# A change to a kernel

A Trainium2 kernel in raw Bass. Each change is traced through the code before it is run; then its result is given, and at the end why.

## The inputs

From the reference program:

~~~python
kernel_name = 'mk_seq_postln_d2_jaxref_r4_d88a14'
~~~

The reference program's inputs, by name, type and shape:

~~~text
L0_attn_x: float32 [4, 2048, 256]
L0_attn_Wq: float32 [256, 256]
L0_attn_bq: float32 [256]
L0_attn_Wk: float32 [256, 256]
L0_attn_bk: float32 [256]
L0_attn_Wv: float32 [256, 256]
L0_attn_bv: float32 [256]
L0_attn_Wo: float32 [256, 256]
L0_attn_bo: float32 [256]
L0_attn_orf: float32 [64, 16]
L0_ffn_w_gate: float32 [704, 256]
L0_ffn_w_up: float32 [704, 256]
L0_ffn_w_down: float32 [256, 704]
L1_attn_wq: float32 [256, 256]
L1_attn_wk_a: float32 [64, 256]
L1_attn_wk_b: float32 [256, 64]
L1_attn_wv_a: float32 [64, 256]
L1_attn_wv_b: float32 [256, 64]
L1_attn_wo: float32 [256, 256]
L1_ffn_w_router: float32 [256, 8]
L1_ffn_wi: float32 [8, 256, 1024]
L1_ffn_wo: float32 [8, 1024, 256]
~~~

## The kernel

This version passes the check below. Parts that the changes do not touch are left out, as marked.

~~~python
from contextlib import ExitStack
import numpy as np
import concourse.bass as bass
from concourse import mybir
F32 = mybir.dt.float32
BF16 = mybir.dt.bfloat16
I32 = mybir.dt.int32
U32 = mybir.dt.uint32
ALU = mybir.AluOpType
ACT = mybir.ActivationFunctionType
AX = mybir.AxisListType.X
P = 128
NT = 64
D = 256
CH = 16
EPS_LN = 1e-5
MAGIC = 1.5 * 2.0 ** 22
SLOTS = 2560
CAP = 160
ORDER = "MVMSSMBSMS"
class Done:
    def __init__(self, sem=None, value=None):
        self.sem, self.value, self.needed = sem, value, False
class Queue:
    def __init__(self, sem):
        self.sem, self.items = sem, []
    def do(self, fn):
        d = Done(self.sem)
        self.items.append((fn, d))
        return d
    def wait(self, *dones):
        for d in dones:
            if d is not None:
                d.needed = True
                self.items.append((None, d))
    def number(self):
        n = 0
        for fn, d in self.items:
            if fn is not None and d.needed and d.sem is self.sem:
                n += 1
                d.value = n
    def emit(self, eng):
        seen = {}
# ... lines 44 to 54 left out
class Dmas:
    def __init__(self, queue, sems):
        self.queue, self.sems, self.n, self.last = queue, sems, 0, [None] * len(sems)
    def start(self, fn):
        i = self.n % len(self.sems)
        self.n += 1
        v = 16
        if self.last[i] is not None:
            self.queue.wait(self.last[i])
            v = self.last[i].value + 16
        d = Done(self.sems[i], v)
        self.queue.items.append((fn, d))
        self.last[i] = d
        return d
    def drain(self):
        self.queue.wait(*self.last)
def build(nc, t):
    with ExitStack() as ctx:
        program(nc, t, ctx)
def program(nc, t, ctx):
    def sb(name, shape, dt=F32):
        return ctx.enter_context(nc.sbuf_tensor(name, shape, dt))
    def sem(name):
        return ctx.enter_context(nc.semaphore(name))
    def dram(name, shape, dt=F32):
        return nc.dram_tensor(name, shape, dt, kind="Internal").ap()
    PE, AC, VE, PO, SP = (Queue(sem(n)) for n in ("s_pe", "s_act", "s_dve", "s_pool", "s_sp"))
    dma = Dmas(SP, [sem(f"s_d{i}") for i in range(24)])
    pdma = Dmas(PO, [sem(f"s_g{i}") for i in range(16)])
    ps = ctx.enter_context(nc.psum_tensor("ps", [P, 4096], F32))
    bank = lambda i, n=1: ps[:, 512 * i:512 * (i + n)]
    ident = sb("identity", [P, P])
# ... lines 87 to 91 left out
    ARENA = 52200
    arena = sb("arena", [P, ARENA])
    X = arena[:, 0:NT * D].rearrange("p (a b) -> p a b", a=NT)
    L = sb("L", [P, 64, 8])[:, :, :]
    top = [NT * D]
    def take(shape, dt=F32):
        n = int(np.prod(shape[1:]))
        w = n if dt in (F32, I32, U32) else (n + 1) // 2
        w = (w + 7) // 8 * 8
        v = arena[:, top[0]:top[0] + w]
        top[0] += w
        assert top[0] <= ARENA, top[0]
        if dt != F32:
            v = v.bitcast(dt)
        v = v[:, 0:n]
        if len(shape) == 3:
            v = v.rearrange("p (a b) -> p a b", a=shape[1])
        elif len(shape) == 4:
            v = v.rearrange("p (a b c) -> p a b c", a=shape[1], b=shape[2])
        elif len(shape) == 5:
            v = v.rearrange("p (a b c d) -> p a b c d", a=shape[1], b=shape[2], c=shape[3])
        return v
    def load(dst, src):
        return dma.start(lambda e: e.dma_start(dst, src))
    def copy(q, dst, src):
        if q is AC:
            return AC.do(lambda e: e.activation(dst, src, ACT.Copy))
        return q.do(lambda e: e.tensor_copy(dst, src))
    def mm(out, a, b, start=True, stop=True, skip=False):
        return PE.do(lambda e: e.matmul(out, a, b, start=start, stop=stop, skip_group_check=skip))
    def tr(out, a, n=P):
        return PE.do(lambda e: e.transpose(out, a, ident[0:n, 0:n]))
    def tt(q, out, a, b, op):
        return q.do(lambda e: e.tensor_tensor(out, a, b, op))
    def ts(q, out, a, s1, s2, op0, op1=None):
        if op1 is None:
            return q.do(lambda e: e.tensor_scalar(out, a, s1, None, op0))
        return q.do(lambda e: e.tensor_scalar(out, a, s1, s2, op0, op1))
    def stt(out, a, s, b, op0, op1):
        return VE.do(lambda e: e.scalar_tensor_tensor(out=out, in0=a, scalar=s, in1=b, op0=op0, op1=op1))
    def red(out, a, op, **k):
        return VE.do(lambda e: e.tensor_reduce(out, a, AX, op, **k))
    def act(out, a, f, bias=0.0, scale=1.0):
        return AC.do(lambda e: e.activation(out, a, f, bias=bias, scale=scale))
    ready = {}
    ready["ident"] = load(ident[:, :], t["ident"])
    ready["nhalf"] = PO.do(lambda e: e.memset(nhalf[:, :], -0.5))
    ln_n = [0]
    def norm_stats(v, written):
        i = ln_n[0] % 8
        ln_n[0] += 1
        VE.wait(*written)
        for j in range(4):
            src = v[:, j, :]
            dst = stat[:, i, j, :]
            s = VE.do(lambda e, src=src, dst=dst: e.bn_stats(dst, src))
        VE.wait(s)
        for j in range(4):
            dst, src = mv[:, i, j, :], stat[:, i, j, :]
            a = VE.do(lambda e, src=src, dst=dst: e.bn_aggr(dst, src))
        PO.wait(a, ready["nhalf"])
        vp = ts(PO, vpe[:, i, :], mv[:, i, :, 1], EPS_LN, None, ALU.add)
        PO.wait(vp)
        r = tt(PO, rstd[:, i, :], vpe[:, i, :], nhalf[:, :], ALU.pow)
        return i, r
    def norm_apply(v, i, r, q=None):
        q = q or VE
        q.wait(r)
        d = []
        for j in range(4):
            dst = v[:, j, :]
            m, s = mv[:, i, j, 0:1], rstd[:, i, j:j + 1]
            d.append(q.do(lambda e, dst=dst, m=m, s=s: e.tensor_scalar(dst, dst, m, s, ALU.subtract, ALU.mult)))
        return d
    def quant(x, n, sc, rs, xn, c, done, split=True):
        b = n // 16
        blk = lambda v: v.rearrange("p (b k) -> p b k", k=16)
        wide = lambda v: v.unsqueeze(2).to_broadcast([P, b, 16])
        VE.wait(*done)
        d = red(rs, blk(x), ALU.max, apply_absolute_value=True)
        VE.wait(d)
        d = ts(VE, sc, rs, 1.0 / 6.0, 1e-12, ALU.mult, ALU.max)
        VE.wait(d)
        d = VE.do(lambda e: e.reciprocal(rs, sc))
        VE.wait(d)
        d = ts(VE, rs, rs, 1.0 - 2.0 ** -24, None, ALU.mult)
        VE.wait(d)
        d = tt(VE, blk(xn), blk(x), wide(rs), ALU.mult)
        VE.wait(d)
        d = ts(VE, c.bitcast(I32), xn.bitcast(I32), 0x7F800000, None, ALU.bitwise_and)
        VE.wait(d)
        d = ts(VE, c, c, 1.0, MAGIC, ALU.max, ALU.mult)
        q = PO if split else VE
        q.wait(d)
        d = tt(q, xn, xn, c, ALU.add)
        q.wait(d)
        d = tt(q, xn, xn, c, ALU.subtract)
        def rescale(q):
            q.wait(d)
            return tt(q, blk(xn), blk(xn), wide(sc), ALU.mult)
        return rescale
    wgT = take([P, 2, 704])
    wuT = take([P, 2, 704])
    wdT = take([P, 6, 256])
    mark0 = top[0]
    W = take([P, 1536])
    wxn, wc = take([P, 1536]), take([P, 1536])
    wsc, wrs = take([P, 96]), take([P, 96])
    last_tr = None
    evs = []
    zero = VE.do(lambda e: e.memset(W[:, :], 0.0))
    for name, dst in (("wg", wgT), ("wu", wuT), ("wd", wdT)):
        SP.wait(zero if name == "wg" else q)
        if name == "wd":
            d = [load(W[:, 0:1408].rearrange("p (a b) -> p a b", a=2), t["wd"].rearrange("(a p) b -> p a b", p=P))]
        else:
            d = [load(W[:, 0:1280].rearrange("p (a b) -> p a b", a=5), t[name][0:640, :].rearrange("(a p) b -> p a b", p=P)),
                 load(W[0:64, 1280:1536], t[name][640:704, :])]
        q = quant(W[:, :], 1536, wsc, wrs, wxn, wc, d + ([last_tr] if last_tr else []), split=False)(VE)
        PE.wait(q, ready["ident"])
        for a in range(6):
            if evs:
                PE.wait(evs[-2] if len(evs) > 1 else None)
            bk = bank(a % 2)
            n = 64 if a == 5 else P
            for kt in range(2):
                o = bk[0:n, kt * P:(kt + 1) * P] if name == "wd" else bk[:, kt * P:kt * P + n]
                src = wxn[:, kt * 704 + a * P:kt * 704 + a * P + n] if name == "wd" else wxn[0:n, a * 256 + kt * P:a * 256 + (kt + 1) * P]
                last_tr = PE.do(lambda e, o=o, src=src, k=(P if name == "wd" else n): e.transpose(o, src, ident[0:k, 0:k]))
            AC.wait(last_tr)
            if name == "wd":
                evs.append(copy(AC, dst[0:n, a, :], bk[0:n, 0:256]))
            else:
                evs.append(copy(AC, dst[:, :, a * P:a * P + n], bk[:, 0:256].rearrange("p (k n) -> p k n", k=2)[:, :, 0:n]))
    ready["w4"] = evs[-1]
    bfree = [[evs[-2]], [evs[-1]]] + [[] for _ in range(6)]
    top[0] = mark0
    SP.wait(last_tr)
    PO.wait(last_tr)
    VE.wait(last_tr)
    AC.wait(last_tr)
    WT = {n: take([P, 2, 256]) for n in "qkvo"}
    wl = {n: load(WT[n].rearrange("p a b -> p (a b)"), t[f"W{n}T"]) for n in "kvqo"}
    bqk = {n: take([P, 2]) for n in "qk"}
    bl = {n: load(bqk[n], t["b" + n]) for n in "qk"}
    bvo = {n: take([P, 256]) for n in "vo"}
    bl.update({n: load(bvo[n], t["b" + n]) for n in "vo"})
    Wblk, nblk = take([P, 512]), take([P, 512])
    nl = load(nblk, t["nblk"])
    z = VE.do(lambda e: e.memset(Wblk, 0.0))
    SP.wait(z)
    for h in range(8):
        load(Wblk[16 * h:16 * h + 16, 64 * h:64 * h + 64], t["orfT"])
    VE.wait(*dma.last)
    wb = ts(VE, Wblk, Wblk, 0.5, None, ALU.mult)
    kvV, kvD = take([P, 8, 32]), take([P, 8, 32])
    VE.do(lambda e: e.memset(kvV, 0.0))
    kz = VE.do(lambda e: e.memset(kvD, 0.0))
    xT = [take([P, 2, 512]) for _ in range(3)]
    qT = [take([P, 2, 512]) for _ in range(2)]
    q2 = [take([P, 2, 512]) for _ in range(2)]
    va = [take([P, 4, 8, 33]) for _ in range(2)]
    vz = [VE.do(lambda e, v=v: e.memset(v, 1.0)) for v in va]
    phi = [take([P, 1024]) for _ in range(3)]
    phq = [take([P, 4, 512]) for _ in range(2)]
    rB = take([P, 512])
    aT = [take([P, 2, 512]) for _ in range(2)]
    xl = []
    for C in range(CH):
        xl.append(load(X[:, 4 * C:4 * C + 4, :], t["x"][512 * C:512 * C + 512, :].rearrange("(a p) d -> p a d", p=P)))
    xo = []
    for C in range(CH):
        PO.wait(xl[C], bl["o"])
        v = X[:, 4 * C:4 * C + 4, :]
        xo.append(tt(PO, v, v, bvo["o"].unsqueeze(1).to_broadcast([P, 4, D]), ALU.add))
    xT_free = [[], [], []]
    qT_free, q2_free, va_free = [[], []], [[], []], [[], []]
    phi_free, phq_free, aT_free = [[], [], []], [[], []], [[], []]
    rB_free = []
    nx = [0]
    nq = [0]
    nphi = [0]
    def fetch(C):
        i = nx[0] % 3
        nx[0] += 1
        SP.wait(*xT_free[i])
        return i, load(xT[i].rearrange("p a b -> p (a b)"), t["xT"][C, :, :])
    def project(w, xi, xd):
        i = nq[0] % 2
        nq[0] += 1
        PE.wait(wl[w], xd)
        e = []
        for ht in range(2):
            PE.wait(*bfree[ht])
            for k in range(2):
                d = mm(bank(ht), WT[w][:, k, ht * P:(ht + 1) * P], xT[xi][:, k, :], k == 0, k == 1)
            AC.wait(d, bl[w], *qT_free[i])
            e.append(act(qT[i][:, ht, :], bank(ht), ACT.Identity, bias=bqk[w][:, ht:ht + 1]))
            bfree[ht] = [e[-1]]
        PO.wait(*e, *q2_free[i])
        s = tt(PO, q2[i], qT[i], qT[i], ALU.mult)
        return i, e, s, d
    order = []
    for b in range(4):
        order += [("k", 4 * b + c) for c in range(4)] + [("q", 4 * b + c) for c in range(4)]
    pend = [fetch(order[0][1]), fetch(order[1][1])]
    kv_free, kv_done = [], []
    final0 = []
    for n, (kind, C) in enumerate(order):
        if n + 2 < len(order):
            pass
        xi, xd = pend.pop(0)
        c = C % 4
        if kind == "k":
            i, e, s, last = project("k", xi, xd)
            ev = []
            for j in range(4):
                PE.wait(wl["v"], *bfree[6])
                for k in range(2):
                    d = mm(bank(6)[:, 0:256], xT[xi][:, k, j * P:(j + 1) * P], WT["v"][:, k, :], k == 0, k == 1)
                VE.wait(d, bl["v"], vz[i], *va_free[i])
                ev.append(tt(VE, va[i][:, j, :, 0:32], bank(6)[:, 0:256].rearrange("p (a b) -> p a b", a=8),
                             bvo["v"].rearrange("p (a b) -> p a b", a=8), ALU.add))
                bfree[6] = [ev[-1]]
            xT_free[xi] = [d]
            kvs = []
            def kv(j, f, pd):
                PE.wait(pd, ev[j])
                if c == 0 and j == 0:
                    PE.wait(*bfree[7])
                for p in range(8):
                    d = mm(bank(7)[:, 33 * p:33 * p + 33], phi[f][:, p * P:(p + 1) * P], va[i][:, j, p, :],
                           c == 0 and j == 0 and p == 0, c == 3 and j == 3, True)
                phi_free[f] = [d]
                return d
            prev = None
            for j in range(4):
                bb = 2 + 2 * (j % 2)
                PE.wait(*e, s, wb, nl, *bfree[bb])
                for ht in range(2):
                    mm(bank(bb + ht), qT[i][:, ht, j * P:(j + 1) * P], Wblk, True, False)
                    d = mm(bank(bb + ht), q2[i][:, ht, j * P:(j + 1) * P], nblk, False, True)
                f = nphi[0] % 3
                nphi[0] += 1
                AC.wait(d, *phi_free[f])
                a = act(phi[f], bank(bb, 2), ACT.Exp)
                bfree[bb] = [a]
                bfree[bb + 1] = [a]
                PO.wait(a)
                a = ts(PO, phi[f], phi[f], 1e-6, 0.125, ALU.add, ALU.mult)
                if prev:
                    kv(*prev)
                prev = (j, f, a)
            dk = kv(*prev)
            qT_free[i], q2_free[i], va_free[i] = [d], [d], [dk]
            if c == 3:
                VE.wait(dk, kz, *kv_free)
                src = bank(7)[:, 0:264].rearrange("p (a b) -> p a b", a=8)
                copy(VE, kvV[0:64, :, 0:16], src[0:64, :, 0:16])
                copy(VE, kvV[64:128, :, 16:32], src[64:128, :, 16:32])
                copy(VE, kvD[0:64, :, 0:16], src[0:64, :, 32:33].to_broadcast([64, 8, 16]))
                kvd = copy(VE, kvD[64:128, :, 16:32], src[64:128, :, 32:33].to_broadcast([64, 8, 16]))
                bfree[7] = [kvd]
        else:
            i, e, s, last = project("q", xi, xd)
            xT_free[xi] = [last]
            for ht in range(2):
                ds = []
                PE.wait(*e, s, wb, nl)
                for j in range(4):
                    PE.wait(*bfree[2 + j])
                    r = slice(32 * j, 32 * j + 32)
                    mm(bank(2 + j), Wblk[r, P * j:P * j + P], qT[i][r, ht, :], True, False)
                for j in range(4):
                    r = slice(32 * j, 32 * j + 32)
                    ds.append(mm(bank(2 + j), nblk[r, P * j:P * j + P], q2[i][r, ht, :], False, True))
                pq = phq[ht]
                adds = []
                for g in range(2):
                    AC.wait(ds[2 * g + 1], *phq_free[ht])
                    a = act(pq[:, 2 * g:2 * g + 2, :].rearrange("p a b -> p (a b)"), bank(2 + 2 * g, 2), ACT.Exp)
                    bfree[2 + 2 * g] = bfree[3 + 2 * g] = [a]
                    PO.wait(a)
                    v = pq[:, 2 * g:2 * g + 2, :]
                    adds.append(ts(PO, v, v, 1e-6, 0.125, ALU.add, ALU.mult))
                PE.wait(*adds, kvd, *bfree[6], *bfree[7])
                for j in range(4):
                    r = slice(32 * j, 32 * j + 32)
                    mm(bank(7)[r, :], kvD[:, 4 * ht + j, :], pq[:, j, :])
                d1 = PE.items[-1][1]
                for j in range(4):
                    r = slice(32 * j, 32 * j + 32)
                    d = mm(bank(6)[r, :], kvV[:, 4 * ht + j, :], pq[:, j, :])
                phq_free[ht] = [d]
                VE.wait(d1, *rB_free)
                a = VE.do(lambda e: e.reciprocal(rB, bank(7)))
                bfree[7] = [a]
                VE.wait(a, d, *aT_free[C % 2])
                at = tt(VE, aT[C % 2][:, ht, :], bank(6), rB, ALU.mult)
                bfree[6] = [at]
                rB_free = [at]
            kv_free = [d]
            qT_free[i], q2_free[i] = [ds[-1]], [ds[-1]]
            wr = []
            for j in range(4):
                bb = j % 2
                PE.wait(at, wl["o"], *bfree[bb])
                for k in range(2):
                    d = mm(bank(bb)[:, 0:256], aT[C % 2][:, k, j * P:(j + 1) * P], WT["o"][:, k, :], k == 0, k == 1)
                T = 4 * C + j
                VE.wait(d, xo[C])
                wr.append(tt(VE, X[:, T, :], bank(bb)[:, 0:256], X[:, T, :], ALU.add))
                bfree[bb] = [wr[-1]]
            aT_free[C % 2] = [d]
            xv = X[:, 4 * C:4 * C + 4, :]
            final0.append(norm_apply(xv, *norm_stats(xv, wr)))
        if n + 2 < len(order):
            pend.append(fetch(order[n + 2][1]))
    top[0] = mark0
    s0 = [PE.items[-1][1], final0[-1][-1], kvd]
    NB = 4
    xq = [take([P, 256]) for _ in range(NB)]
# ... lines 414 to 422 left out
    for q in (AC, VE, PO, PE):
        q.wait(*s0)
    xq_free, hn_free = [[] for _ in range(NB)], [[] for _ in range(NB)]
    xqT_free, hT_free = [[], []], [[], []]
    sg_free = [[], []]
    done1 = {}
    def quant_x(T):
        i = T % NB
        return quant(X[:, T, :], 256, xs[i][0], xs[i][1], xq[i], xc[i], final0[T // 4] + xq_free[i])(PO)
    def turn_x(T, xd):
        i, b = T % NB, T % 2
        PE.wait(xd, *bfree[6])
        for k in range(2):
            d = tr(bank(6)[:, k * P:(k + 1) * P], xq[i][:, k * P:(k + 1) * P])
        xq_free[i] = [d]
        AC.wait(d, *xqT_free[b])
        a = copy(AC, xqT[b], bank(6)[:, 0:256].rearrange("p (a b) -> p a b", a=2))
        bfree[6] = [a]
        return a
    def up(T, a):
        i, b = T % NB, T % 2
        PE.wait(a, ready["w4"])
        for w, b0 in ((wgT, 0), (wuT, 2)):
            PE.wait(*bfree[b0], *bfree[b0 + 1])
# ... lines 447 to 458 left out
        bfree[2] = bfree[3] = [h]
        sg_free[b] = [h]
        return h
    def quant_h(T, hd):
        i = T % NB
        return quant(hh[i], 704, hs[i][0], hs[i][1], hn[i], hc[i], [hd])
# ... lines 465 to 484 left out
    def down(T, turned):
        b = T % 2
        PE.wait(*turned, *bfree[7])
        for k in range(6):
            n = 64 if k == 5 else P
            d = mm(bank(7)[:, 0:256], hT[b][0:n, k, :], wdT[0:n, k, :], k == 0, k == 5)
        hT_free[b] = [d]
        VE.wait(d)
        w = tt(VE, X[:, T, :], bank(7)[:, 0:256], X[:, T, :], ALU.add)
        bfree[7] = [w]
        return w
# ... lines 496 to 500 left out
    late = []
    def settle(T0, xv, st):
        f = norm_apply(xv, *st)
        SP.wait(*f)
        stored1.append(load(x1d[P * T0:P * T0 + 512, :].rearrange("(a p) d -> p a d", p=P), xv))
        final1.append(f)
    xts, hts = {0: turn_x(0, xds[0])}, {}
    for T in range(NT + 3):
# ... lines 509 to 529 left out
    top[0] = 0
# ... lines 531 to 544 left out
    QS = take([P, 8, 2048], BF16)
    KS = take([P, 8, 2048], BF16)
    QM = take([P, 4, 2048], BF16)
    KM = take([P, 4, 2048], BF16)
    VA = [take([P, 16, 128]) for _ in range(2)]
# ... lines 550 to 584 left out
    bfree = [[wq_d], [wk_d]] + [[] for _ in range(6)]
    vst_free = [[VE.do(lambda e, v=v: e.memset(v, 1.0))] for v in vst]
    ones_d = VE.do(lambda e: e.memset(KS[96:98, :, :], 1.0))
    PBF = [[] for _ in range(8)]
# ... lines 589 to 595 left out
    def prep(b, bks):
        st, n = [], 0
        def nb():
            nonlocal n
            n += 1
            bb = bks[n % len(bks)]
            PE.wait(*bfree[bb])
            return bb
        for c in range(4):
            C = 4 * b + c
            SP.wait(*pf["xc"])
            xd = load(xc2, x1d[512 * C:512 * C + 512, :].rearrange("(a p) d -> p a d", p=P))
            yield
# ... lines 609 to 688 left out
    def fetch_max(n, i, free):
        b, g = groups[n]
        h = 4 * g + i
        SP.wait(*prepared[b], *free)
        return [load(m[r:r + 64, i, :], dr[b, 0:4, 16 * h:16 * h + 16, :])
                for m, dr in ((QM, qd), (KM, kd)) for r in (0, 64)]
# ... lines 695 to 741 left out
    def finish(b, w):
        at2 = at2s[b % 2]
        for q4 in range(4):
# ... lines 745 to 748 left out
            for j in range(4):
                T = 4 * q4 + j
# ... lines 751 to 794 left out
    def background():
        while bg:
            try:
                next(bg[0])
                return
            except StopIteration:
                bg.pop(0)
# ... lines 802 to 824 left out
        def values(st):
            qc, kt = steps[st]
            four = [exps.pop(0) for _ in range(4)]
            PE.wait(*[a for _, a in four])
            if kt == 0:
                PE.wait(*bfree[3])
            for i in range(4):
                d = mm(bank(3)[32 * i:32 * i + 32, :], VA[n % 2][:, kt, 32 * i:32 * i + 32], Pb[four[i][0]], kt == 0, kt == 15)
            for f, _ in four:
                PBF[f] = [d]
            return d
# ... lines 836 to 878 left out
    for _ in prep(0, [0, 1, 2, 3, 4]):
        pass
    mx = maxima()
    while 0 not in rows:
        next(mx)
    ld = {0: fetch_group(0)}
    for _ in range(16):
# ... lines 886 to 900 left out
    top[0] = 0
# ... lines 902 to 905 left out
    X = take([P, NT, D])
# ... lines 907 to 918 left out
    M = take([P, 16, 2, 32], BF16)
# ... lines 920 to 932 left out
    bfree = [[] for _ in range(8)]
# ... lines 934 to 995 left out
    for T in range(NT):
# ... lines 997 to 1008 left out
    wfree, hfree, xrfree, xrTfree, erfree = [[], []], [[], []], [[], []], [[], []], [[], []]
    SP.wait(zl)
    SEGS = [(0, 128), (128, 128), (256, 64)]
    wloads = {}
    def wload(e_):
        i = e_ % 2
        SP.wait(*wfree[i])
        wloads[e_] = [load(wi[i].rearrange("p a b -> p (a b)"), t["wi"][e_, :, :]),
                      load(wo[i].rearrange("p a b -> p (a b)"), t["wo2"][e_, :, :])]
    wload(0)
    wload(1)
    SP.wait(*disp)
    eod = []
    bfree = [[] for _ in range(8)]
    for b_ in range(4, 8):
        bfree[b_] = [c1]
    for e_ in range(8):
        i = e_ % 2
        SP.wait(*xrfree[i])
        base = 320 * e_
        d1 = [load(xr[i][:, 0:2, :], xin[base:base + 256, :].rearrange("(a p) d -> p a d", p=P)),
              load(xr[i][0:64, 2, :], xin[base + 256:base + 320, :])]
        PE.wait(*d1)
        for k in range(2):
            PE.wait(*bfree[k])
# ... lines 1034 to 1065 left out
        wfree[i] = [d]
        SP.wait(a)
        erfree[i] = [load(eo[base:base + 256, :].rearrange("(a p) d -> p a d", p=P), er[i][:, 0:2, :]),
                     load(eo[base + 256:base + 320, :], er[i][0:64, 2, :])]
# ... lines 1070 to 1075 left out
    wr = []
    outs = []
    VE.wait(*disp, *xld)
    for T in range(NT):
# ... lines 1080 to 1093 left out
        if T % 4 == 3:
            xv = X[:, T - 3:T + 1, :]
            f = norm_apply(xv, *norm_stats(xv, [w]))
            SP.wait(*f)
            outs.append(load(t["out"][P * (T - 3):P * (T + 1), :].rearrange("(a p) d -> p a d", p=P), X[:, T - 3:T + 1, :]))
    dma.drain()
# ... lines 1100 to 1104 left out
    def _(eng):
        PE.emit(eng)
    @block.scalar
    def _(eng):
        AC.emit(eng)
    @block.vector
    def _(eng):
        VE.emit(eng)
    @block.gpsimd
    def _(eng):
        PO.emit(eng)
    @block.sync
    def _(eng):
        SP.emit(eng)
def layout(inputs):
# ... lines 1120 to 1122 left out
    kt = lambda w, n: f(np.asarray(w).T.reshape(-1, P, n).transpose(1, 0, 2).reshape(P, -1))
# ... lines 1124 to 1141 left out
    c = np.zeros((P, 512), np.float32)
    for h in range(8):
        c[16 * h:16 * h + 16, 64 * h:64 * h + 64] = -0.125
    a["nblk"] = c
# ... lines 1146 to 1176 left out
def kernel(**inputs):
    import concourse.bacc as _bacc
    from concourse.bass_utils import run_bass_kernel_spmd as _run
    nc = _bacc.Bacc("TRN2", target_bir_lowering=False, num_devices=1)
    arrays = layout(inputs)
    t = {n: nc.dram_tensor("in_" + n, v.shape, mybir.dt.from_np(v.dtype), kind="ExternalInput").ap() for n, v in arrays.items()}
    t["out"] = nc.dram_tensor("out_y", (8192, D), F32, kind="ExternalOutput").ap()
    build(nc, t)
    r = _run(nc, [{"in_" + n: v for n, v in arrays.items()}], core_ids=[0])
    return r.results[0]["out_y"].reshape(4, 2048, D)
~~~

## The check

Each version is built for the chip and then run in the instruction-level simulator with its race detector on. The run must end, and the outputs must be finite and agree with the reference within bounds. A version can fail by a data race, a semaphore race, a deadlock, NaN or inf, wrong values, a read of memory that it has not written, or a refusal by the build. The simulator fills memory that was never written with NaN and refuses most reads of bytes that still belong to an earlier tile. The race detector takes semaphore waits and drains, with what follows from them, as order. Queue order serves between TensorE's matmuls and transposes, except in the row-tile case below; on another engine it does not order a compute instruction's write after an earlier compute instruction's read, whatever the distance. It also counts as data races, when nothing orders them, two engines on one PSUM bank and 32-partition quadrant, reads included; two matmuls from different row tiles of one tiling mode into one bank and quadrant; and two Pool instructions in which different Q7 cores both read or both write the same 16 partitions, the cores being counted from each operand's start partition. A wait on an engine's compute instruction covers its earlier compute instructions. Most reads of SBUF or PSUM bytes last written under another tensor's name are refused, padding included.

## Change 1, to the kernel above

~~~diff
--- before.py
+++ after.py
@@ -194,221 +194,304 @@
     wuT = take([P, 2, 704])
     wdT = take([P, 6, 256])
     mark0 = top[0]
-    W = take([P, 1536])
-    wxn, wc = take([P, 1536]), take([P, 1536])
-    wsc, wrs = take([P, 96]), take([P, 96])
-    last_tr = None
-    evs = []
-    zero = VE.do(lambda e: e.memset(W[:, :], 0.0))
-    for name, dst in (("wg", wgT), ("wu", wuT), ("wd", wdT)):
-        SP.wait(zero if name == "wg" else q)
-        if name == "wd":
-            d = [load(W[:, 0:1408].rearrange("p (a b) -> p a b", a=2), t["wd"].rearrange("(a p) b -> p a b", p=P))]
-        else:
-            d = [load(W[:, 0:1280].rearrange("p (a b) -> p a b", a=5), t[name][0:640, :].rearrange("(a p) b -> p a b", p=P)),
-                 load(W[0:64, 1280:1536], t[name][640:704, :])]
-        q = quant(W[:, :], 1536, wsc, wrs, wxn, wc, d + ([last_tr] if last_tr else []), split=False)(VE)
-        PE.wait(q, ready["ident"])
-        for a in range(6):
-            if evs:
-                PE.wait(evs[-2] if len(evs) > 1 else None)
-            bk = bank(a % 2)
-            n = 64 if a == 5 else P
-            for kt in range(2):
-                o = bk[0:n, kt * P:(kt + 1) * P] if name == "wd" else bk[:, kt * P:kt * P + n]
-                src = wxn[:, kt * 704 + a * P:kt * 704 + a * P + n] if name == "wd" else wxn[0:n, a * 256 + kt * P:a * 256 + (kt + 1) * P]
-                last_tr = PE.do(lambda e, o=o, src=src, k=(P if name == "wd" else n): e.transpose(o, src, ident[0:k, 0:k]))
-            AC.wait(last_tr)
+    bfree = [[] for _ in range(8)]
+    tmpw = NT * D - 8192
+    W, wxn, wc = (arena[:, tmpw + 1536 * i:tmpw + 1536 * i + 1536] for i in range(3))
+    wsc, wrs = (arena[:, tmpw + 4608 + 96 * i:tmpw + 4704 + 96 * i] for i in range(2))
+    def weights():
+        zero = VE.do(lambda e: e.memset(W, 0.0))
+        last = q = None
+        for name, dst in (("wg", wgT), ("wu", wuT), ("wd", wdT)):
+            SP.wait(zero if name == "wg" else q)
             if name == "wd":
-                evs.append(copy(AC, dst[0:n, a, :], bk[0:n, 0:256]))
+                d = [load(W[:, 0:1408].rearrange("p (a b) -> p a b", a=2), t["wd"].rearrange("(a p) b -> p a b", p=P))]
             else:
-                evs.append(copy(AC, dst[:, :, a * P:a * P + n], bk[:, 0:256].rearrange("p (k n) -> p k n", k=2)[:, :, 0:n]))
-    ready["w4"] = evs[-1]
-    bfree = [[evs[-2]], [evs[-1]]] + [[] for _ in range(6)]
-    top[0] = mark0
-    SP.wait(last_tr)
-    PO.wait(last_tr)
-    VE.wait(last_tr)
-    AC.wait(last_tr)
+                d = [load(W[:, 0:1280].rearrange("p (a b) -> p a b", a=5), t[name][0:640, :].rearrange("(a p) b -> p a b", p=P)),
+                     load(W[0:64, 1280:1536], t[name][640:704, :])]
+            yield
+            q = quant(W, 1536, wsc, wrs, wxn, wc, d + [last])(PO)
+            yield
+            yield
+            for a in range(6):
+                PE.wait(q, ready["ident"], *bfree[7])
+                bk = bank(7)
+                n = 64 if a == 5 else P
+                for kt in range(2):
+                    o = bk[0:n, kt * P:(kt + 1) * P] if name == "wd" else bk[:, kt * P:kt * P + n]
+                    src = wxn[:, kt * 704 + a * P:kt * 704 + a * P + n] if name == "wd" else wxn[0:n, a * 256 + kt * P:a * 256 + (kt + 1) * P]
+                    last = PE.do(lambda e, o=o, src=src, k=(P if name == "wd" else n): e.transpose(o, src, ident[0:k, 0:k]))
+                AC.wait(last)
+                if name == "wd":
+                    w = copy(AC, dst[0:n, a, :], bk[0:n, 0:256])
+                else:
+                    w = copy(AC, dst[:, :, a * P:a * P + n], bk[:, 0:256].rearrange("p (k n) -> p k n", k=2)[:, :, 0:n])
+                bfree[7] = [w]
+                yield
+        ready["w4"] = w
+        ready["w4_turned"] = last
     WT = {n: take([P, 2, 256]) for n in "qkvo"}
-    wl = {n: load(WT[n].rearrange("p a b -> p (a b)"), t[f"W{n}T"]) for n in "kvqo"}
     bqk = {n: take([P, 2]) for n in "qk"}
-    bl = {n: load(bqk[n], t["b" + n]) for n in "qk"}
     bvo = {n: take([P, 256]) for n in "vo"}
-    bl.update({n: load(bvo[n], t["b" + n]) for n in "vo"})
-    Wblk, nblk = take([P, 512]), take([P, 512])
-    nl = load(nblk, t["nblk"])
-    z = VE.do(lambda e: e.memset(Wblk, 0.0))
-    SP.wait(z)
-    for h in range(8):
-        load(Wblk[16 * h:16 * h + 16, 64 * h:64 * h + 64], t["orfT"])
-    VE.wait(*dma.last)
-    wb = ts(VE, Wblk, Wblk, 0.5, None, ALU.mult)
-    kvV, kvD = take([P, 8, 32]), take([P, 8, 32])
-    VE.do(lambda e: e.memset(kvV, 0.0))
-    kz = VE.do(lambda e: e.memset(kvD, 0.0))
-    xT = [take([P, 2, 512]) for _ in range(3)]
+    Wblk = take([P, 512])
+    n8 = take([P, 8])
+    nq = take([P, 2, 96])
+    selq = take([P, 8, P], BF16)
+    kvS = take([P, 256])
+    kvV = [take([P, 8, 32]) for _ in range(2)]
+    kvD = [take([P, 8, 32]) for _ in range(2)]
+    xk = [take([P, 2, 512]) for _ in range(2)]
+    xq_ = [take([P, 2, 512]) for _ in range(2)]
+    kT = [take([P, 2, 512]) for _ in range(2)]
+    k2 = [take([P, 2, 512]) for _ in range(2)]
     qT = [take([P, 2, 512]) for _ in range(2)]
-    q2 = [take([P, 2, 512]) for _ in range(2)]
-    va = [take([P, 4, 8, 33]) for _ in range(2)]
-    vz = [VE.do(lambda e, v=v: e.memset(v, 1.0)) for v in va]
+    q2 = take([P, 2, 512])
+    va = [take([P, 4, 16, 32]) for _ in range(2)]
+    ns = [take([P, 4, 16]) for _ in range(2)]
     phi = [take([P, 1024]) for _ in range(3)]
     phq = [take([P, 4, 512]) for _ in range(2)]
     rB = take([P, 512])
+    stk = take([P, 512], BF16)
+    m2 = take([P, 512], BF16)
+    sr = take([P, 512])
     aT = [take([P, 2, 512]) for _ in range(2)]
-    xl = []
-    for C in range(CH):
-        xl.append(load(X[:, 4 * C:4 * C + 4, :], t["x"][512 * C:512 * C + 512, :].rearrange("(a p) d -> p a d", p=P)))
-    xo = []
-    for C in range(CH):
-        PO.wait(xl[C], bl["o"])
+    def fetch(C, buf, free):
+        SP.wait(*free)
+        return load(buf.rearrange("p a b -> p (a b)"), t["xT"][C, :, :])
+    wl, bl = {}, {}
+    wl["k"] = load(WT["k"].rearrange("p a b -> p (a b)"), t["WkT"])
+    xkd = [fetch(0, xk[0], []), fetch(1, xk[1], [])]
+    bl["k"] = load(bqk["k"], t["bk"])
+    wl["v"] = load(WT["v"].rearrange("p a b -> p (a b)"), t["WvT"])
+    bl["v"] = load(bvo["v"], t["bv"])
+    cl = [load(n8, t["n8"]), load(nq.rearrange("p a b -> p (a b)"), t["nq"])]
+    z = VE.do(lambda e: e.memset(Wblk, 0.0))
+    SP.wait(z)
+    ol = [load(Wblk[16 * h:16 * h + 16, 64 * h:64 * h + 64], t["orfT"]) for h in range(8)]
+    VE.wait(*ol)
+    wb = ts(VE, Wblk, Wblk, 0.5, None, ALU.mult)
+    va_free = [[VE.do(lambda e, v=v: e.memset(v, 1.0))] for v in va]
+    for v in kvV + kvD:
+        kz = PO.do(lambda e, v=v: e.memset(v, 0.0))
+    for n in "qo":
+        wl[n] = load(WT[n].rearrange("p a b -> p (a b)"), t[f"W{n}T"])
+    bl["q"] = load(bqk["q"], t["bq"])
+    bl["o"] = load(bvo["o"], t["bo"])
+    sl = load(phq[0][0:96, 0:2, :].rearrange("p a b -> p (a b)"), t["selq"])
+    PO.wait(sl)
+    sq = copy(PO, selq[0:96].rearrange("p a b -> p (a b)"), phq[0][0:96, 0:2, :].rearrange("p a b -> p (a b)"))
+    xo = {}
+    def residual(C):
+        x = load(X[:, 4 * C:4 * C + 4, :], t["x"][512 * C:512 * C + 512, :].rearrange("(a p) d -> p a d", p=P))
+        PO.wait(x, bl["o"])
         v = X[:, 4 * C:4 * C + 4, :]
-        xo.append(tt(PO, v, v, bvo["o"].unsqueeze(1).to_broadcast([P, 4, D]), ALU.add))
-    xT_free = [[], [], []]
-    qT_free, q2_free, va_free = [[], []], [[], []], [[], []]
-    phi_free, phq_free, aT_free = [[], [], []], [[], []], [[], []]
-    rB_free = []
-    nx = [0]
-    nq = [0]
+        xo[C] = tt(PO, v, v, bvo["o"].unsqueeze(1).to_broadcast([P, 4, D]), ALU.add)
+    fr = {n: [[], []] for n in ("xk", "xq", "kT", "k2", "qT", "ns", "aT", "kv")}
+    fr.update({n: [] for n in ("q2", "rB", "stk", "sr", "kvS")})
+    fr["phi"] = [[], [], []]
+    fr["phq"] = [[sq], []]
     nphi = [0]
-    def fetch(C):
-        i = nx[0] % 3
-        nx[0] += 1
-        SP.wait(*xT_free[i])
-        return i, load(xT[i].rearrange("p a b -> p (a b)"), t["xT"][C, :, :])
-    def project(w, xi, xd):
-        i = nq[0] % 2
-        nq[0] += 1
-        PE.wait(wl[w], xd)
-        e = []
-        for ht in range(2):
-            PE.wait(*bfree[ht])
-            for k in range(2):
-                d = mm(bank(ht), WT[w][:, k, ht * P:(ht + 1) * P], xT[xi][:, k, :], k == 0, k == 1)
-            AC.wait(d, bl[w], *qT_free[i])
-            e.append(act(qT[i][:, ht, :], bank(ht), ACT.Identity, bias=bqk[w][:, ht:ht + 1]))
-            bfree[ht] = [e[-1]]
-        PO.wait(*e, *q2_free[i])
-        s = tt(PO, q2[i], qT[i], qT[i], ALU.mult)
-        return i, e, s, d
-    order = []
-    for b in range(4):
-        order += [("k", 4 * b + c) for c in range(4)] + [("q", 4 * b + c) for c in range(4)]
-    pend = [fetch(order[0][1]), fetch(order[1][1])]
-    kv_free, kv_done = [], []
-    final0 = []
-    for n, (kind, C) in enumerate(order):
-        if n + 2 < len(order):
-            pass
-        xi, xd = pend.pop(0)
-        c = C % 4
-        if kind == "k":
-            i, e, s, last = project("k", xi, xd)
-            ev = []
+    kvd = {}
+    final0 = [None] * CH
+    def keys(b):
+        pend = None
+        def products(f, i, j, pd, vd, first):
+            PE.wait(pd, vd)
+            if first:
+                PE.wait(*bfree[3])
+            for G in range(4):
+                for k in range(4):
+                    h = 8 * (G // 2) + 2 * k + G % 2
+                    d = mm(bank(3)[32 * k:32 * k + 32, 64 * G:64 * G + 64], va[i][:, j, h, :], phi[f][:, 64 * h:64 * h + 64],
+                           first and G == 0, False, True)
+            fr["phi"][f] = [d]
+            return d
+        for c in range(4):
+            C = 4 * b + c
+            i = C % 2
+            e = []
+            for ht in range(2):
+                PE.wait(wl["k"], xkd[i], *bfree[0])
+                for k in range(2):
+                    d = mm(bank(0), WT["k"][:, k, ht * P:(ht + 1) * P], xk[i][:, k, :], k == 0, k == 1)
+                AC.wait(d, bl["k"], *fr["kT"][i])
+                e.append(act(kT[i][:, ht, :], bank(0), ACT.Identity, bias=bqk["k"][:, ht:ht + 1]))
+                bfree[0] = [e[-1]]
+                PO.wait(e[-1], *fr["k2"][i])
+                s = tt(PO, k2[i][:, ht, :], kT[i][:, ht, :], kT[i][:, ht, :], ALU.mult)
+                yield
+            for g in range(2):
+                PE.wait(wl["v"], *bfree[0])
+                for j in (0, 1):
+                    for k in range(2):
+                        d = mm(bank(0)[:, 256 * j:256 * j + 256], xk[i][:, k, (2 * g + j) * P:(2 * g + j + 1) * P], WT["v"][:, k, :], k == 0, k == 1)
+                VE.wait(d, bl["v"], *va_free[i])
+                for j in (0, 1):
+                    vd = tt(VE, va[i][:, 2 * g + j, :, 0:16], bank(0)[:, 256 * j:256 * j + 256].rearrange("p (a b) -> p a b", a=16),
+                            bvo["v"].rearrange("p (a b) -> p a b", a=16), ALU.add)
+                bfree[0] = [vd]
+                yield
+            fr["xk"][i] = [d]
+            if C + 2 < CH:
+                xkd[i] = fetch(C + 2, xk[i], fr["xk"][i])
+            PE.wait(s, *cl, *bfree[0])
             for j in range(4):
-                PE.wait(wl["v"], *bfree[6])
-                for k in range(2):
-                    d = mm(bank(6)[:, 0:256], xT[xi][:, k, j * P:(j + 1) * P], WT["v"][:, k, :], k == 0, k == 1)
-                VE.wait(d, bl["v"], vz[i], *va_free[i])
-                ev.append(tt(VE, va[i][:, j, :, 0:32], bank(6)[:, 0:256].rearrange("p (a b) -> p a b", a=8),
-                             bvo["v"].rearrange("p (a b) -> p a b", a=8), ALU.add))
-                bfree[6] = [ev[-1]]
-            xT_free[xi] = [d]
-            kvs = []
-            def kv(j, f, pd):
-                PE.wait(pd, ev[j])
-                if c == 0 and j == 0:
-                    PE.wait(*bfree[7])
-                for p in range(8):
-                    d = mm(bank(7)[:, 33 * p:33 * p + 33], phi[f][:, p * P:(p + 1) * P], va[i][:, j, p, :],
-                           c == 0 and j == 0 and p == 0, c == 3 and j == 3, True)
-                phi_free[f] = [d]
-                return d
-            prev = None
+                for ht in range(2):
+                    d = mm(bank(0)[:, 16 * j + 8 * ht:16 * j + 8 * ht + 8], k2[i][:, ht, j * P:(j + 1) * P], n8)
+            fr["k2"][i] = [d]
+            AC.wait(d, *fr["ns"][i])
+            nd = copy(AC, ns[i].rearrange("p a b -> p (a b)"), bank(0)[:, 0:64])
+            bfree[0] = [nd]
             for j in range(4):
-                bb = 2 + 2 * (j % 2)
-                PE.wait(*e, s, wb, nl, *bfree[bb])
+                PE.wait(e[0], e[1], wb, *bfree[1], *bfree[2])
                 for ht in range(2):
-                    mm(bank(bb + ht), qT[i][:, ht, j * P:(j + 1) * P], Wblk, True, False)
-                    d = mm(bank(bb + ht), q2[i][:, ht, j * P:(j + 1) * P], nblk, False, True)
+                    d = mm(bank(1 + ht), kT[i][:, ht, j * P:(j + 1) * P], Wblk)
                 f = nphi[0] % 3
                 nphi[0] += 1
-                AC.wait(d, *phi_free[f])
-                a = act(phi[f], bank(bb, 2), ACT.Exp)
-                bfree[bb] = [a]
-                bfree[bb + 1] = [a]
+                VE.wait(d, nd, *fr["phi"][f])
+                a = tt(VE, phi[f].rearrange("p (a b) -> p a b", a=16), bank(1, 2).rearrange("p (a b) -> p a b", a=16),
+                       ns[i][:, j, :].unsqueeze(2).to_broadcast([P, 16, 64]), ALU.add)
+                bfree[1] = bfree[2] = [a]
+                AC.wait(a)
+                a = act(phi[f], phi[f], ACT.Exp)
                 PO.wait(a)
                 a = ts(PO, phi[f], phi[f], 1e-6, 0.125, ALU.add, ALU.mult)
-                if prev:
-                    kv(*prev)
-                prev = (j, f, a)
-            dk = kv(*prev)
-            qT_free[i], q2_free[i], va_free[i] = [d], [d], [dk]
-            if c == 3:
-                VE.wait(dk, kz, *kv_free)
-                src = bank(7)[:, 0:264].rearrange("p (a b) -> p a b", a=8)
-                copy(VE, kvV[0:64, :, 0:16], src[0:64, :, 0:16])
-                copy(VE, kvV[64:128, :, 16:32], src[64:128, :, 16:32])
-                copy(VE, kvD[0:64, :, 0:16], src[0:64, :, 32:33].to_broadcast([64, 8, 16]))
-                kvd = copy(VE, kvD[64:128, :, 16:32], src[64:128, :, 32:33].to_broadcast([64, 8, 16]))
-                bfree[7] = [kvd]
-        else:
-            i, e, s, last = project("q", xi, xd)
-            xT_free[xi] = [last]
+                if pend:
+                    dk = products(*pend)
+                    if pend[2] == 3:
+                        va_free[pend[1]] = [dk]
+                pend = (f, i, j, a, vd, c == 0 and j == 0)
+                yield
+            fr["kT"][i] = [d]
+            fr["ns"][i] = [a]
+        dk = products(*pend)
+        va_free[i] = [dk]
+        AC.wait(dk, *fr["kvS"])
+        a = copy(AC, kvS, bank(3)[:, 0:256])
+        bfree[3] = [a]
+        yield
+        PE.wait(a, ready["ident"], *bfree[0])
+        for ht in range(2):
+            d = tr(bank(0)[:, P * ht:P * ht + P], kvS[:, P * ht:P * ht + P])
+        fr["kvS"] = [d]
+        V, Dn = kvV[b % 2], kvD[b % 2]
+        VE.wait(d, kz, *fr["kv"][b % 2])
+        v = bank(0)[:, 0:256].rearrange("p (a b) -> p a b", a=8)
+        copy(VE, V[0:64, :, 0:16], v[0:64, :, 0:16])
+        copy(VE, V[64:128, :, 16:32], v[64:128, :, 0:16])
+        copy(VE, Dn[0:64, :, 0:16], v[0:64, :, 16:32])
+        kvd[b] = copy(VE, Dn[64:128, :, 16:32], v[64:128, :, 16:32])
+        bfree[0] = [kvd[b]]
+        yield
+    def queries(b):
+        V, Dn = kvV[b % 2], kvD[b % 2]
+        stats = None
+        for c in range(4):
+            C = 4 * b + c
+            i = C % 2
+            e = []
             for ht in range(2):
-                ds = []
-                PE.wait(*e, s, wb, nl)
-                for j in range(4):
-                    PE.wait(*bfree[2 + j])
-                    r = slice(32 * j, 32 * j + 32)
-                    mm(bank(2 + j), Wblk[r, P * j:P * j + P], qT[i][r, ht, :], True, False)
-                for j in range(4):
-                    r = slice(32 * j, 32 * j + 32)
-                    ds.append(mm(bank(2 + j), nblk[r, P * j:P * j + P], q2[i][r, ht, :], False, True))
-                pq = phq[ht]
+                PE.wait(wl["q"], xqd[i], *bfree[4])
+                for k in range(2):
+                    d = mm(bank(4), WT["q"][:, k, ht * P:(ht + 1) * P], xq_[i][:, k, :], k == 0, k == 1)
+                AC.wait(d, bl["q"], *fr["qT"][i])
+                e.append(act(qT[i][:, ht, :], bank(4), ACT.Identity, bias=bqk["q"][:, ht:ht + 1]))
+                bfree[4] = [e[-1]]
+                PO.wait(e[-1], *fr["q2"])
+                s = tt(PO, q2[:, ht, :], qT[i][:, ht, :], qT[i][:, ht, :], ALU.mult)
+                yield
+            fr["xq"][i] = [d]
+            if C + 2 < CH:
+                xqd[i] = fetch(C + 2, xq_[i], fr["xq"][i])
+            if stats:
+                final0[C - 1] = norm_apply(*stats)
+                stats = None
+            PE.wait(s, *cl, *bfree[4])
+            for ht in range(2):
+                d = mm(bank(4)[0:96, :], nq[:, ht, :], q2[:, ht, :], ht == 0, ht == 1)
+            fr["q2"] = [d]
+            AC.wait(d, *fr["stk"])
+            a = copy(AC, stk[0:96, :], bank(4)[0:96, :])
+            VE.wait(a, *fr["sr"])
+            r = tt(VE, sr[0:96, :], bank(4)[0:96, :], stk[0:96, :], ALU.subtract)
+            bfree[4] = [r]
+            VE.wait(r)
+            copy(VE, stk[32:64, :], sr[32:64, :])
+            m = copy(VE, m2[64:96, :], sr[64:96, :])
+            VE.wait(m)
+            m = tt(VE, stk[64:96, :], sr[64:96, :], m2[64:96, :], ALU.subtract)
+            fr["sr"] = [m]
+            yield
+            for ht in range(2):
                 adds = []
                 for g in range(2):
-                    AC.wait(ds[2 * g + 1], *phq_free[ht])
-                    a = act(pq[:, 2 * g:2 * g + 2, :].rearrange("p a b -> p (a b)"), bank(2 + 2 * g, 2), ACT.Exp)
-                    bfree[2 + 2 * g] = bfree[3 + 2 * g] = [a]
+                    PE.wait(*e, wb, *bfree[5], *bfree[6])
+                    for k in range(2):
+                        p = 2 * g + k
+                        mm(bank(5 + k), Wblk[:, P * p:P * p + P], qT[i][:, ht, :], True, False)
+                    PE.wait(m, sq)
+                    for k in range(2):
+                        d = mm(bank(5 + k), selq[0:96, 4 * ht + 2 * g + k, :], stk[0:96, :], False, True)
+                    AC.wait(d, *fr["phq"][ht])
+                    v = phq[ht][:, 2 * g:2 * g + 2, :]
+                    a = act(v.rearrange("p a b -> p (a b)"), bank(5, 2), ACT.Exp)
+                    bfree[5] = bfree[6] = [a]
                     PO.wait(a)
-                    v = pq[:, 2 * g:2 * g + 2, :]
                     adds.append(ts(PO, v, v, 1e-6, 0.125, ALU.add, ALU.mult))
-                PE.wait(*adds, kvd, *bfree[6], *bfree[7])
-                for j in range(4):
-                    r = slice(32 * j, 32 * j + 32)
-                    mm(bank(7)[r, :], kvD[:, 4 * ht + j, :], pq[:, j, :])
-                d1 = PE.items[-1][1]
-                for j in range(4):
-                    r = slice(32 * j, 32 * j + 32)
-                    d = mm(bank(6)[r, :], kvV[:, 4 * ht + j, :], pq[:, j, :])
-                phq_free[ht] = [d]
-                VE.wait(d1, *rB_free)
-                a = VE.do(lambda e: e.reciprocal(rB, bank(7)))
-                bfree[7] = [a]
-                VE.wait(a, d, *aT_free[C % 2])
-                at = tt(VE, aT[C % 2][:, ht, :], bank(6), rB, ALU.mult)
-                bfree[6] = [at]
-                rB_free = [at]
-            kv_free = [d]
-            qT_free[i], q2_free[i] = [ds[-1]], [ds[-1]]
+                    yield
+                PE.wait(*adds, kvd[b], *bfree[7])
+                for k in range(4):
+                    d = mm(bank(7)[32 * k:32 * k + 32, :], Dn[:, 4 * ht + k, :], phq[ht][:, k, :])
+                VE.wait(d, *fr["rB"])
+                r = VE.do(lambda e: e.reciprocal(rB, bank(7)))
+                bfree[7] = [r]
+                PE.wait(*bfree[4])
+                for k in range(4):
+                    d = mm(bank(4)[32 * k:32 * k + 32, :], V[:, 4 * ht + k, :], phq[ht][:, k, :])
+                fr["phq"][ht] = [d]
+                VE.wait(r, d, *fr["aT"][i])
+                at = tt(VE, aT[i][:, ht, :], bank(4), rB, ALU.mult)
+                bfree[4] = [at]
+                fr["rB"] = [at]
+                yield
+            fr["stk"] = [d]
+            fr["qT"][i] = [d]
+            fr["kv"][b % 2] = [d]
+            yield
             wr = []
-            for j in range(4):
-                bb = j % 2
+            for g in range(2):
+                bb = (7, 4)[g]
                 PE.wait(at, wl["o"], *bfree[bb])
-                for k in range(2):
-                    d = mm(bank(bb)[:, 0:256], aT[C % 2][:, k, j * P:(j + 1) * P], WT["o"][:, k, :], k == 0, k == 1)
-                T = 4 * C + j
+                for j in range(2):
+                    for k in range(2):
+                        T = 2 * g + j
+                        d = mm(bank(bb)[:, 256 * j:256 * j + 256], aT[i][:, k, T * P:(T + 1) * P], WT["o"][:, k, :], k == 0, k == 1)
                 VE.wait(d, xo[C])
-                wr.append(tt(VE, X[:, T, :], bank(bb)[:, 0:256], X[:, T, :], ALU.add))
+                v = X[:, 4 * C + 2 * g:4 * C + 2 * g + 2, :]
+                wr.append(tt(VE, v, bank(bb).rearrange("p (a b) -> p a b", a=2), v, ALU.add))
                 bfree[bb] = [wr[-1]]
-            aT_free[C % 2] = [d]
+                yield
+            fr["aT"][i] = [d]
             xv = X[:, 4 * C:4 * C + 4, :]
-            final0.append(norm_apply(xv, *norm_stats(xv, wr)))
-        if n + 2 < len(order):
-            pend.append(fetch(order[n + 2][1]))
+            stats = (xv, *norm_stats(xv, wr))
+        yield
+        final0[C] = norm_apply(*stats)
+    def together(*gens):
+        gens = list(gens)
+        while gens:
+            for g in list(gens):
+                if next(g, gens) is gens:
+                    gens.remove(g)
+    for C in range(8):
+        residual(C)
+    xqd = [fetch(0, xq_[0], []), fetch(1, xq_[1], [])]
+    together(keys(0), weights())
+    SP.wait(ready["w4_turned"])
+    for C in range(8, CH):
+        residual(C)
+    for b in range(4):
+        together(queries(b), *([keys(b + 1)] if b < 3 else []))
     top[0] = mark0
-    s0 = [PE.items[-1][1], final0[-1][-1], kvd]
+    s0 = [PE.items[-1][1], final0[-1][-1]]
     NB = 4
     xq = [take([P, 256]) for _ in range(NB)]
     xc = [take([P, 256]) for _ in range(NB)]
@@ -1139,10 +1222,14 @@
     a["wr"] = f(np.asarray(inputs["L1_ffn_w_router"]).reshape(2, P, 8).transpose(1, 0, 2).reshape(P, 16))
     a["wi"] = f(np.asarray(inputs["L1_ffn_wi"]).reshape(8, 2, P, 1024).transpose(0, 2, 1, 3).reshape(8, P, 2048))
     a["wo2"] = f(np.asarray(inputs["L1_ffn_wo"]).reshape(8, 8, P, D).transpose(0, 2, 1, 3).reshape(8, P, 2048))
-    c = np.zeros((P, 512), np.float32)
+    n8, nq, sq = np.zeros((P, 8), np.float32), np.zeros((P, 2, 96), np.float32), np.zeros((96, 8, 2, 64), np.float32)
     for h in range(8):
-        c[16 * h:16 * h + 16, 64 * h:64 * h + 64] = -0.125
-    a["nblk"] = c
+        n8[16 * h:16 * h + 16, h] = -0.125
+        for i in range(3):
+            for k in range(2):
+                nq[16 * h:16 * h + 16, k, 32 * i + 8 * k + h] = -0.125
+                sq[32 * i + 8 * k + h, 4 * k + h // 2, h % 2] = 1.0
+    a["n8"], a["nq"], a["selq"] = n8, nq.reshape(P, 192), sq.reshape(96, 1024)
     a["ident"] = np.eye(P, dtype=np.float32)
     inv = (1.0 / 10000.0 ** (np.arange(0, 16, 2, dtype=np.float32) / 16)).astype(np.float32)
     ang = np.arange(16, dtype=np.float32)[:, None] * inv[None, :]
~~~

### Trace

1. The diff in order.
- Weight quantization becomes the generator `weights()`. Temporaries sit at arena columns 8192 to 12992, the transposes use bank 7, and `quant` ends on Pool.
- Tiles are retaken: `n8`, `nq`, `selq`, `kvS`, doubled `kvV`/`kvD`, split `xk`/`xq_`, `ns`, `stk`, `m2`, `sr`.
- Loads are reordered, and `residual(C)` replaces two loops.
- `keys(b)` uses banks 0 to 3 and `queries(b)` banks 4 to 7. `together` interleaves them.
- `s0` loses `kvd`. `layout` builds `n8`, `nq`, `selq` in place of `nblk`.

2. Space, in words. `mark0` is 16384 + 1408 + 1408 + 1536 = 20736. The new takes:
- WT 2048, bqk 16, bvo 512, Wblk 512, n8 8, nq 192, selq 512, kvS 256, kvV and kvD 1024: 5080.
- xk, xq_, kT, k2, qT 10240, then q2 1024: 16344.
- va 4096, ns 128, phi 3072, phq 4096: 27736.
- rB 512, stk and m2 512, sr 512, aT 2048: 31320.

The end is 52056, or 208224 bytes, against 52200 (208800 bytes). The assert holds with 576 bytes spare, and the arena tensor itself is unchanged.

3. Do the weight temporaries collide with X? `residual(0..7)` fills columns 0 to 8191. W begins at 8192 and `wrs` ends at 12992. Chunks 8 to 15 load only after `SP.wait(ready["w4_turned"])`. That transpose follows `PE.wait(q, ...)`, and q is Pool's rescale, which follows all VE and Pool reads of W, wc, wsc and wrs. The removed waits on `last_tr` guarded takes overlapping W; the new takes start at 20736, outside it.

4. Reuse among wg, wu, wd. The W reload has `SP.wait(q)`. The next `quant` waits its loads and `[last]`, so wxn is not overwritten before the transposes read it; `last` is None at first and `Queue.wait` skips None. Rows 64 to 127 of W's tail keep the memset zeros for wg and wu. Bank 7 alternates through `bfree[7] = [w]`.

5. `keys(0)`, chunk 0. Bank 0 goes PE to AC (`e`) twice, PE to VE (`vd`) twice, then PE to AC (`nd`); every reuse has `*bfree[0]`. The V groups at columns 0 and 256 each close before the next start clears bits, and data stay. `n8` yields columns 16j+8ht+h, which `ns` reads as [4,16].

6. phi ring: trip n uses slot n % 3. The product for trip n-1 is issued in trip n, so the product for n-3 was issued in trip n-2 and `fr["phi"][f]` is current. The chain is VE add, AC exp, Pool scale, PE, each with a wait. `va_free[pend[1]]` is set when j = 3 drains in the next chunk, before chunk C+2 writes that va; at C = 4b+3 the final `products` sets it.

7. Does bank 3 lose sums, since only `first and G == 0` starts? For each k the start clears the whole bank in quadrant k, by the Trainium skill's PSUM page. G = 1, 2, 3 then find clear bits and overwrite; later trips add. Each k is its own quadrant, so no start reaches another's bits. `stop` has no hardware effect by that page, and `skip` is set.

8. Do the heads line up? Row 32k+r, column 64G holds head 8(G//2)+2k+G%2. The transpose of half ht gives partition 64(G%2)+feature and column 128ht+32k+r, so `v[0:64, 4ht+k]` is head 8ht+2k and `v[64:128]` is the next. r 0 to 15 are values; 16 to 31 come from va's ones, so Dn is the denominator. Queries use `4 * ht + k` with phq feature pair k: consistent.

9. The query norm. `nq` puts three copies on rows 32i+8ht+h; unused rows get zero weights, so all 96 rows are finite. AC writes bf16 `stk`, VE forms `sr`, then `stk[32:64]`, `m2`, `stk[64:96]`: a three-part split. selq sends row 32i+8k+h to pair 4k+h//2, half h%2, and the matmul index is `4 * ht + 2 * g + k`, matching. Adding three bf16 parts in fp32 PSUM keeps the value closely.

10. VE same-engine hazards there. `VE.wait(r)` precedes the `stk[32:64]` overwrite of bytes r read; it also covers the previous chunk's read of `m2`. `VE.wait(m)` precedes the last subtraction, and `fr["sr"]` guards `sr`. PE waits `m`, the last VE write. AC's next `stk` write waits `fr["stk"]`, a later PE matmul. All operands of the partial ops start at the same partition, and each VE op has at most one PSUM input.

11. Banks 4 to 7. Bank 4 is read by AC, then by VE after `VE.wait(a, ...)`; PE's next write waits `[r]`. Bank 7 waits `[r]` of the reciprocal, with rB guarded by `fr["rB"]`. Banks 5 and 6 are read only by AC and guarded by its exp. The 96-row matmul begins at row 0 like the 128-row one before it, so the bank sees no second row-tile position.

12. Staging: selq passes through `phq[0]`, and `fr["phq"] = [[sq], []]` holds AC off until Pool has copied it. Each Pool operand here starts at partition 0, so core shares coincide. kvV and kvD are zeroed with `kz` awaited; `fr["kv"][b%2]` was set by `queries(b-2)`, complete in trace order before `keys(b)` starts.

13. Deferred norm: `stats` uses one of eight mv slots and is applied one chunk later; `VE.wait(s)` orders any later slot reuse. The last chunk is applied after the loop, so `final0` is full. `PE.items[-1][1]` is the final output matmul, and the last norm_apply follows the Pool `r`. The kvd copies precede the queries, so dropping kvd loses nothing.

14. Can a wait cycle arise? Every wait names an instruction already recorded, so following record order always makes progress. DMA waits likewise name earlier transfers. Late lambdas bind `rB`, `Wblk` and `W`, and no printed later line rebinds them.

15. Nothing survived. The riskiest new access is the chunk 8 to 15 load over the weight temporaries, closed by `SP.wait(ready["w4_turned"])`; next is the bank 3 accumulation, closed by the per-quadrant start. The rest of `layout` is left out. The forecast is a pass.

Verdict before the run: it passes the check (chance of passing: 83 in 100).

### Result

The version passed the check.

## Why change 1 passed

A near version failed with a data race:

~~~text
RaceCondition: Serialization hazard (Pool instruction with Q7 core 2 reading SBUF partitions 32-47 then Pool instruction with Q7 core 0 reading SBUF partitions 32-47): the earlier instruction is Pool instruction #64 and engine Pool is only synchronized with Pool instructions through #63 when the current instruction issues; two Q7 cores both reading, or both writing, the same 16 SBUF partitions at the same time can corrupt data and hang the Pool engine (seen on trn2 hardware). Make the Pool engine wait for the earlier instruction's completion before it issues the current one.
Earlier instruction:
[cut]
~~~

From that version to this one:

~~~diff
--- before.py
+++ after.py
@@ -415,9 +415,9 @@
             r = tt(VE, sr[0:96, :], bank(4)[0:96, :], stk[0:96, :], ALU.subtract)
             bfree[4] = [r]
-            PO.wait(r)
-            copy(PO, stk[32:64, :], sr[32:64, :])
-            m = copy(PO, m2[64:96, :], sr[64:96, :])
-            PO.wait(m)
-            m = tt(PO, stk[64:96, :], sr[64:96, :], m2[64:96, :], ALU.subtract)
+            VE.wait(r)
+            copy(VE, stk[32:64, :], sr[32:64, :])
+            m = copy(VE, m2[64:96, :], sr[64:96, :])
+            VE.wait(m)
+            m = tt(VE, stk[64:96, :], sr[64:96, :], m2[64:96, :], ALU.subtract)
             fr["sr"] = [m]
             yield
~~~

The place most easily broken is the three-part split of the query norm, where operands start at partitions 32 and 64. This version runs it on the Vector engine: `VE.wait(r)`, `copy(VE, stk[32:64, :], sr[32:64, :])`, `m = copy(VE, m2[64:96, :], sr[64:96, :])`, `VE.wait(m)`, then the subtraction on VE.

The near version issued the same three operations on `PO`. By the rule in the check and the message, a Pool instruction's Q7 cores are counted from each operand's start partition, and two cores must not both read, or both write, the same 16 partitions unordered. An operand starting at 32 gives partitions 32-47 to core 0; one starting at partition 0 gives them to core 2. The message names that pair: core 2 reading 32-47 in Pool instruction #64, then core 0 reading 32-47. The later one is likely the copy from `sr[32:64, :]`, and #64 likely a preceding full-height Pool instruction; the message as printed names neither line. `PO.wait(r)` waited on a VE instruction, which did not cover #64.

With the split on VE, the printed Pool compute instructions of the attention phase start at partition 0, so their core shares agree. The VE waits order the remaining reads and writes.

The trace in hindsight. The forecast was right. Step 12 decided it: "Each Pool operand here starts at partition 0, so core shares coincide" is the property the near version lacked. Step 10 covered the same lines for VE order, without naming the Pool alternative.

Step 13 holds: in the call that reuses an mv slot, eight calls later, `VE.wait(s)` names a bn_stats issued after the earlier norm_apply, and a wait on an engine's compute instruction covers its earlier compute instructions, so the new bn_aggr follows the old reads.

Step 2's sums recount correctly: 52056 columns, 208224 bytes, 576 bytes spare. The pass settles the bank 3 accumulation doubt of step 7 for the simulator; the chip was not run. Step 15 noted the left-out part of `layout`; the printed lines carry the verdict.

To carry over. When a change puts a partial-partition operation beside full-height Pool work, check each Pool operand's start partition, since the Q7 cores are counted from it, and whether Pool waits for its own earlier instruction.
